# A change to a kernel

A Trainium2 kernel in raw Bass. Each change is traced through the code before it is run; then its result is given, and at the end why.

## The inputs

From the reference program:

~~~python
kernel_name = 'mk_metaformer_d2_conv_nhwc768_r4_4c4161'
~~~

The reference program's inputs, by name, type and shape:

~~~text
x: float32 [8, 16, 16, 192]
L0_conv_qkv_w: float32 [576, 192]
L0_conv_qkv_b: float32 [576]
L0_conv_proj_w: float32 [192, 192]
L0_conv_proj_b: float32 [192]
L0_conv_rel_pos_h: float32 [27, 16]
L0_conv_rel_pos_w: float32 [27, 16]
L0_ffn_in_weight: float32 [768, 192]
L0_ffn_in_bias: float32 [768]
L0_ffn_out_weight: float32 [768, 192]
L1_conv_w1: complex64 [4, 48, 48]
L1_conv_b1: complex64 [4, 48]
L1_conv_w2: complex64 [4, 48, 48]
L1_conv_b2: complex64 [4, 48]
L1_conv_Wb: float32 [192, 192]
L1_conv_bb: float32 [192]
L1_ffn_gate_w: float32 [8, 192]
L1_ffn_w1: float32 [8, 192, 768]
L1_ffn_b1: float32 [8, 768]
L1_ffn_w2: float32 [8, 768, 192]
L1_ffn_b2: float32 [8, 192]
~~~

## The kernel

This version passes the check below. Parts that the changes do not touch are left out, as marked.

~~~python
from contextlib import ExitStack
import concourse.bass as bass
from concourse import mybir
F32 = mybir.dt.float32
BF16 = mybir.dt.bfloat16
I32 = mybir.dt.int32
ALU = mybir.AluOpType
ACT = mybir.ActivationFunctionType
X = mybir.AxisListType.X
ds = bass.ds
P = 128
NIMG = 8
SIDE = 16
TOK = SIDE * SIDE
NTOK = NIMG * TOK
NT = NTOK // P
D = 192
C = 96
# ... lines 19 to 21 left out
HD = 16
# ... lines 23 to 32 left out
HID = 768
HT = HID // P
FREQ = SIDE * (SIDE // 2 + 1)
FT = FREQ // 2
# ... lines 37 to 39 left out
FREE = NE * CAP
GROUPS = NT // 4
DX = D + 4
XB = 4
W1W = HT * P + HT // 2 * P + HT
BIG = -1.0e30
DOWN, UP = 122144, 181376
# ... lines 47 to 55 left out
def metaformer(nc, a, out):
    with ExitStack() as ctx:
# ... lines 58 to 63 left out
        ps = ctx.enter_context(nc.psum_tensor("ps", [P, 8, 512], F32))
# ... lines 65 to 68 left out
        xs_d = dram("xs_d", (FREE + P, DX))
        x = sb("x", [P, NT, D])
        ident = sb("ident", [P, P])
# ... lines 72 to 111 left out
        def memory(offset, end):
            pos = [offset]
            def place(name, shape, dt=F32):
                t = nc.alloc_sbuf_tensor_at(name, shape, dt, offset=pos[0])
                size = 4
                for n in shape[1:]:
                    size *= n
                pos[0] += -(-size // 32) * 32
                assert pos[0] <= end
                return t
            return place
        w1e = sb("w1e", [P, NE, W1W])
        w2e = sb("w2e", [P, NE, HT, D])
        b2e = sb("b2e", [P, NE, D])
        up = memory(UP, 229376)
        ao = up("ao", [C + 1, 2, NTOK])
        wproj = up("wproj", [C + 1, 2, D])
        win = up("win", [P, W1W])
        wout = up("wout", [P, HT, D])
        xt = up("xt", [C + 1, 2, 512])
        wb = up("wb", [C + 1, 2, D])
        dft = up("dft", [P, 2, 2 * FREQ])
        idft = up("idft", [FT, 2, 2, TOK])
        aw1 = up("aw1", [C, 2, 3, C])
        aw2 = up("aw2", [C, 2, 2, 2, C])
        ab1 = up("ab1", [C, 2, 2])
        ab2 = up("ab2", [FT, 4 * C])
        down = memory(DOWN, UP)
        xn = down("xn", [P, 4, D])
        xf = down("xf", [C, 2, 2, 2, FREQ])
        y1 = down("y1", [C, 2, 2, 2, FREQ])
# ... lines 143 to 148 stand in the diff
        rev = down("rev", [P, 4, NE])
        step128 = down("step128", [P, NE, 40])
# ... lines 151 to 157 stand in the diff
        rstd4 = down("rstd4", [P, 4])
        g = {n: down("g_" + n, [P, 4, NE]) for n in
             ("logit", "sub", "exp", "prob", "eq", "one1", "one2", "rest", "both", "tot", "cum", "slot", "t")}
        v4 = {n: down("v_" + n, [P, 4]) for n in ("max", "sum", "rsum", "m1", "k1", "m2", "k2", "den", "rden",
                                                  "w1", "w2", "s1", "s2")}
        v8 = {n: down("e_" + n, [P, NE]) for n in ("next", "cnt", "padded", "end")}
        next_i = down("next_i", [P, NE], I32)
        above = down("above", [P, NE, 40])
        ended = down("ended", [P, 40, NE])
        tile = {n: down("tile_" + n, [P, 40]) for n in ("ended", "begin", "used", "inside", "slot", "expert", "rev")}
# ... lines 168 to 178 stand in the diff
        ys = over_ht("ys", [P, 2, D])
        yb = over_ht("yb", [P, D])
        names = ("spare_ok x_in0 x_in1 x_in2 x_in3 ident_in rel_in w1_in w2_in w3_in "
                 "stat_ok aggr_ok var_ok sd_ok rstd_ok ones_ok zero_ok "
                 "n1 t1 xt1_ok q1_ps k1_ps v1_ps q1_ok k1_ok v1_ok k1_out0 k1_out1 q1_out kp_out "
                 "rel_ps relh_ok relw_ok rel_out0 rel_out1 low_ok k1_low q1_low c_low0 c_low1 "
                 "const_in lb0 lb1 lf0 lf1 v_pair "
                 "m_ps m_red m_turned m_row_ok m_in t_ps t_exp pv o_zero o_tr o_rec o_nrm o_ok o_out o_last0 o_last1 "
# ... lines 187 to 197 stand in the diff
        def keys_stored(eng):
            for k in range(2):
                eng.wait_ge(s[f"k1_out{k}"], 1 + 16 * 4 * (NIMG // 2))
            eng.wait_ge(s["kp_out"], 64)
        def rel_copies(eng, copy, r):
            kind = r % 2
            out_ = rels[:, kind, :].rearrange("p (b t) -> p b t", b=NIMG)
            for j in range(4):
                eng.wait_ge(s["rel_ps"], 4 * r + j + 1)
                bank = ps[0:84, 4 * kind + j, :]
                if kind == 0:
                    rows = bank.rearrange("p (r x) -> p r x", r=4)
                    n = NIMG * WS
                    copy(out_[:, :, 4 * WS * j:4 * WS * (j + 1)].rearrange("p b (r w) -> p r b w", r=4),
                         rows[:, :, 0:n].rearrange("p r (b w) -> p r b w", b=NIMG), "relh_ok")
                    copy(out_[:, :, MAINC + 8 * j:MAINC + 8 * (j + 1)].rearrange("p b (r w) -> p r b w", r=4),
                         rows[:, :, n:P].rearrange("p r (b w) -> p r b w", b=NIMG), "relh_ok")
                else:
                    cols = bank.rearrange("p (r b h) -> p r b h", r=4, b=NIMG)
                    full = out_[:, :, 0:MAINC].rearrange("p b (h w) -> p w b h", w=WS)
                    if j < 3:
                        copy(full[:, 4 * j:4 * j + 4], cols, "relw_ok")
                    else:
                        copy(full[:, 12:14], cols[:, 0:2], "relw_ok")
# ... lines 222 to 229 left out
        def _(sp):
            for name in from_one:
                sp.sem_inc(s[name], 1)
# ... lines 233 to 236 left out
            sp.dma_start(ident[:], a["ident"]).then_inc(s["ident_in"], 16)
# ... lines 238 to 248 left out
            sp.dma_start(xs_d[FREE:, :], a["free_rows"]).then_inc(s["free_in"], 16)
            with sp.Fori(0, NIMG // 2) as it:
                for u in range(2):
                    sp.wait_ge(s["k1_low"], 1 + 2 * it + u + 1)
                    for gq in range(2):
                        sp.dma_start(k_d[0][gq * C:(gq + 1) * C, ds(PAD0 + KBLK * u + it * (2 * KBLK), KBLK)],
                                     kst[:, u, gq, :]).then_inc(s[f"k1_out{u}"], 16)
                        sp.dma_start(k_d[1][gq * C:(gq + 1) * C, ds(PAD0 + KBLK * u + it * (2 * KBLK), KBLK)],
# ... lines 257 to 274 left out
            def load_pair(p, n, low, queries_keys=True, positions=True):
                Q, K = (qb, kb) if low else (qa, ka)
                for e in range(2):
                    r = e * HALF
                    sq = s[("lb" if low else "lf") + str(n)]
                    if queries_keys:
                        sp.dma_start(Q[r:r + HD, n, :], q_d[low][ds(HD * e + 2 * HD * p, HD), :]).then_inc(sq, 16)
                        sp.dma_start(K[r:r + HD, n, :], k_d[low][ds(HD * e + 2 * HD * p, HD), :]).then_inc(sq, 16)
                    if positions:
                        for kind in range(2):
                            sp.dma_start(Q[r + HD + WS * kind:r + HD + WS * (kind + 1), n, :],
                                         rel_d[low][kind][ds(WS * e + 2 * WS * p, WS), :]).then_inc(sq, 16)
# ... lines 287 to 347 left out
            for k in range(2):
                sp.wait_ge(s["o_ok"], 1 + 2 * (NPAIR - 1) + k + 1)
                for par in range(2):
                    for e in range(2):
                        r = HALF * par + 32 * e
                        rows = slice(C - 2 * HD + HD * e, C - HD + HD * e)
                        dst = ao[rows, 1, 4 * TOK * k:4 * TOK * (k + 1)].rearrange("p (q par t) -> p q par t", q=2, par=2)
# ... lines 355 to 359 left out
            for dst, name in ((gate, "gate"), (tri, "tri"), (rev, "rev"), (step128, "step128"),
                              (scan0, "scan0"), (first_slot, "first_slot"), (places, "places")):
# ... lines 362 to 367 left out
            sp.dma_start(out[0:NT].rearrange("t p d -> p t d"), x[:]).then_inc(s["res_out"], 16)
            sp.dma_start(out[NT], a["free_rows"][:, 0:D]).then_inc(s["res_out"], 16)
            sp.wait_ge(s["g_run"], GROUPS + 1)
            for e in range(NE):
                first = sp.value_load(next_i[0:1, e:e + 1], min_val=0, max_val=FREE - P)
                sp.dma_start(xs_d[ds(first, P), :], a["free_rows"]).then_inc(s["free_in"], 16)
            def first_slot_of(j):
                return sp.value_load(tile_slot[0:1, ds(j, 1)], min_val=0, max_val=FREE)
            def load_rows(j, b, first=None):
                if first is None:
                    first = first_slot_of(j)
                sp.dma_start(xs[:, b, :], xs_d[ds(first, P), :]).then_inc(s[f"xs_in{b}"], 16)
            sp.wait_ge(s["g_tab"], 2)
            firsts = [first_slot_of(j) for j in range(XB)]
            sp.wait_ge(s["free_in"], 16 * (NE + 1))
            sp.wait_ge(s["sc"], 16 * 2 * NT)
# ... lines 384 to 386 left out
            with sp.Fori(0, rounds) as it:
                for u in range(XB):
                    sp.wait_ge(s["e_ys"], 1 + XB * it + u + 1)
                    load_rows(XB * it + XB + u, u)
            for j in range(XB * (rounds + 1), NTILE):
                sp.wait_ge(s["e_ys"], 1 + j - XB + 1)
                load_rows(j, j % XB)
        @block.gpsimd
        def _(pool):
# ... lines 396 to 412 left out
            def values(p, nbuf):
                for lo, hi, rows in ((0, 2 * NIMG, 98), (2 * NIMG, 3 * NIMG + 1, P)):
                    nc.gpsimd.tensor_copy(
                        vp[0:rows, nbuf, lo:hi, :, 0:HD],
                        v_all[0:rows, lo:hi, ds(p * 32, 32)].rearrange("p k (e d) -> p k e d", e=2)
# ... lines 418 to 426 left out
                pool.wait_ge(s["ones_ok"], lates[0])
            keys_stored(pool)
            pool.wait_ge(s["q1_out"], 64)
            for k in range(2):
                pool.wait_ge(s[f"rel_out{k}"], 64)
            late_op(nc.gpsimd.memset(ao[C:C + 1, :, :], 1.0))
            late_op(nc.gpsimd.memset(xt[C:C + 1, :, :], 1.0))
            for dst, name in ((wproj, "wproj"), (wb, "wb")):
                nc.gpsimd.dma_start(dst[0:C], a[name][0:C]).then_inc(s["w2_in"], 16)
                nc.gpsimd.dma_start(dst[C:C + 1], a[name][C:C + 1]).then_inc(s["w2_in"], 16)
            for dst, name in ((win, "win"), (wout, "wout"), (dft, "dft"), (idft, "idft"), (ab1, "ab1")):
                nc.gpsimd.dma_start(dst[:], a[name]).then_inc(s["w2_in"], 16)
            nc.gpsimd.dma_start(aw1[:, :, 0:2, :], a["aw1"]).then_inc(s["w2_in"], 16)
            nc.gpsimd.dma_start(aw2[:, :, 0, :, :], a["aw2"]).then_inc(s["w2_in"], 16)
            nc.gpsimd.dma_start(aw2[:, :, 1, 1, :], a["aw2"][:, :, 0, :]).then_inc(s["w2_in"], 16)
            nc.gpsimd.dma_start(ab2[:], a["ab2"].broadcast_to([FT, 4 * C])).then_inc(s["w2_in"], 16)
            pool.wait_ge(s["w2_in"], 16 * 13)
            late_op(nc.gpsimd.tensor_scalar(aw1[:, :, 2, :], aw1[:, :, 1, :], -1.0, None, ALU.mult))
            late_op(nc.gpsimd.tensor_scalar(aw2[:, :, 1, 0, :], aw2[:, :, 0, 1, :], -1.0, None, ALU.mult))
            with pool.Fori(0, NPAIR // 2 - 1) as it:
                for nbuf in range(2):
                    pool.wait_ge(s["pv"], 1 + 10 * it + 5 * nbuf + 5)
                    values(2 * it + 2 + nbuf, nbuf)
            for k in range(2):
# ... lines 451 to 466 stand in the diff
                pool.wait_ge(s["e_ys"], 1 + j + 1)
                if j:
                    pool.wait_ge(s["added"], 16 * j)
                nc.gpsimd.indirect_dma_start(
                    acc, bass.IndirectOffsetOnAxis(ap=place_i[:, j % 2:j % 2 + 1], axis=0), ys[:, j % 2, :], None,
                    compute_op=ALU.add).then_inc(s["added"], 16)
            pool.wait_ge(s["added"], 16 * NTILE)
        @block.scalar
        def _(act):
            def copy(dst, src, done):
                nc.scalar.activation(dst, src, ACT.Copy).then_inc(s[done], 1)
            prepared = [0]
            def prepare(func):
                prepared[0] += 1
                nc.scalar.activation(spare[:, prepared[0]:prepared[0] + 1], spare[:, 0:1], func)
            act.wait_ge(s["spare_ok"], 1)
            prepare(ACT.Sqrt)
            parts = [0]
            def deviation(lo, hi):
                parts[0] += 1
                act.wait_ge(s["var_ok"], parts[0])
                nc.scalar.activation(rstd[:, lo:hi], rstd[:, lo:hi], ACT.Sqrt).then_inc(s["sd_ok"], 1)
            act.wait_ge(s["zero_ok"], 4)
            deviation(0, 4)
# ... lines 491 to 493 left out
            def queries(i, u, first):
                act.wait_ge(s["q1_ps"], i + 1)
                copy(qt[:, :, ds(first, TOK)], ps[0:C, 2, :].rearrange("p (g t) -> p g t", g=2), "q1_ok")
            turned_image(0, 0)
            deviation(4, NT)
            with act.Fori(0, NIMG // 2 - 1) as it:
# ... lines 500 to 530 left out
            with act.Fori(0, NPAIR // 2 - 1) as it:
# ... lines 532 to 543 left out
            def gelus(it):
                for m in range(HT):
                    act.wait_ge(s["h_ps"], it * (HT // 2) + m // 2 + 1)
                    if m == 0:
                        act.wait_ge(s["f_ps"], 1 + it * 2)
                    nc.scalar.activation(ht[:, m, :], ps[:, 2 + m % 4, :], ACT.Gelu,
                                         bias=win[:, W1W - HT + m:W1W - HT + m + 1]).then_inc(s["h_ok"], 1)
            def spectrum(it, chunks=(0, 1)):
                for k in [2 * c + i for c in chunks for i in range(2)]:
                    act.wait_ge(s["a_x"], 1 + it * 4 + k + 1)
                    copy(xf[:, k // 2, k % 2, :, :].rearrange("p r f -> p (r f)"), ps[0:C, 2 + k, 0:2 * FREQ], "a_xf")
            def rectified(it):
                for k in range(4):
                    act.wait_ge(s["a_p1"], it * 4 + k + 1)
                    nc.scalar.activation(y1[:, k // 2, k % 2, :, :].rearrange("p i f -> p (i f)"),
                                         ps[0:C, 2 + k, 0:2 * FREQ], ACT.Relu,
# ... lines 560 to 570 left out
            def mixing(it):
                spectrum(it, (0,))
                root(it - 1)
                act.wait_ge(s["a_out"], 1 + it * 2)
                turned_tokens(it + GROUPS)
# ... lines 576 to 586 left out
            for it in range(GROUPS - 1):
                gelus(it)
                turned_hidden(it + 1)
            gelus(GROUPS - 1)
# ... lines 591 to 594 left out
            turned_tokens(GROUPS)
            spectrum(0)
            rectified(0)
            with act.Fori(1, GROUPS - 1) as it:
                mixing(it)
            mixing(GROUPS - 1)
            root(GROUPS - 1)
            turned_rows(GROUPS - 1)
            prepare(ACT.Exp)
            exponentials(GROUPS - 1)
            prepare(ACT.Gelu)
            def gelu(j, u):
                act.wait_ge(s["e_h"], j + 1)
                for m in range(HT):
                    nc.scalar.activation(hts[:, u, m, :], ps[:, 1 + 2 * u + m % 2, m // 2 * P:(m // 2 + 1) * P],
                                         ACT.Gelu, bias=wst[:, u, W1W - HT + m:W1W - HT + m + 1]).then_inc(s["e_g"], 1)
# ... lines 611 to 616 left out
            with act.Fori(0, (NTILE - 3) // XB) as it:
# ... lines 618 to 624 left out
        def _(dve):
            def stats(t):
                nc.vector.bn_stats(stat[:, ds(t, 1), :], x[:, ds(t, 1), :]).then_inc(s["stat_ok"], 1)
            mvf = mv[:].rearrange("p t k -> p (t k)")
            def normal(dst, t):
                return nc.vector.tensor_scalar(dst, x[:, ds(t, 1), :], mvf[:, ds(t * 2, 1)], rstd[:, ds(t, 1)],
                                               ALU.subtract, ALU.mult)
# ... lines 632 to 661 left out
            def keys_values(i, u, outs, t2):
# ... lines 663 to 669 left out
                nc.vector.tensor_copy(v_all[0:98, ds(t2, 2), :],
                                      ps[0:98, 5, 0:2 * D].rearrange("p (k d) -> p k d", k=2)).then_inc(s["v1_ok"], 1)
                dve.wait_ge(s["v1_ps"], t2 + 2)
                nc.vector.tensor_copy(v_all[:, ds(i + 2 * NIMG, 1), :], ps[:, 6:7, 0:D]).then_inc(s["v1_ok"], 1)
            with dve.Fori(0, NIMG // 2 - 1) as it:
# ... lines 675 to 758 left out
            def carry_wait():
                nc.vector.tensor_copy(carry4[:], ident[0:1, 0:1])
            def onto_residual(t, bank, made, group_tile=None):
                xi = x[:, ds(t, 2), :]
# ... lines 763 to 767 left out
                for k in range(2):
                    if group_tile is None:
                        stats(t + k)
                    else:
                        nc.vector.bn_stats(st4[:, group_tile + k, :], x[:, ds(t + k, 1), :]).then_inc(s["n_stat"], 1)
# ... lines 773 to 791 left out
            with dve.Fori(0, GROUPS - 1) as it:
# ... lines 793 to 797 left out
            dve.wait_ge(s["t4"], 1 + GROUPS)
            normals(0)
            residual("f_ps", NT // 2, GROUPS - 1)
            variances(3, NT - 4, NT, 1e-6)
            inv_std(NT - 4, NT)
            def biases(it):
                for k in range(4):
                    dve.wait_ge(s["a_p2"], it * 4 + k + 1)
                    nc.vector.tensor_tensor(y2[:, k // 2, k % 2, :], ps[0:FT, 2 + k, 0:4 * C], ab2[:], ALU.add
                                            ).then_inc(s["a_y2"], 1)
            tt, red = nc.vector.tensor_tensor, nc.vector.tensor_reduce
            chain = [0]
            def link(group, ins):
                chain[0] += 1
                ins.then_inc(s["gchain"], 1)
                dve.wait_ge(s["gchain"], LINKS * group + chain[0])
            def per8(v):
                return v.unsqueeze(2).broadcast_to([P, 4, NE])
            def flat(v):
                return v[:].rearrange("p t e -> p (t e)")
            def by_expert(v):
                return flat(v).rearrange("p (e t) -> p e t", e=NE)
            def mixed(it):
                for k in range(2):
                    dve.wait_ge(s["a_out"], 1 + it * 2 + k + 1)
                    onto_residual(it * 4 + 2 * k, 6 + k, NT + it * 2 + k, 2 * k)
                dve.wait_ge(s["n_stat"], 4 * it + 4)
                carry_wait()
                for k in range(4):
# ... lines 827 to 843 stand in the diff
                link(group, red(v4["max"][:], g["logit"][:], X, ALU.max))
                link(group, tt(g["sub"][:], g["logit"][:], per8(v4["max"][:]), ALU.subtract))
                dve.wait_ge(s["g_exp"], group + 1)
                link(group, red(v4["sum"][:], g["exp"][:], X, ALU.add))
                link(group, nc.vector.reciprocal(v4["rsum"][:], v4["sum"][:]))
                link(group, tt(g["prob"][:], g["exp"][:], per8(v4["rsum"][:]), ALU.mult))
                def pick(p_, m, k_, one):
                    link(group, red(v4[m][:], g[p_][:], X, ALU.max))
                    link(group, tt(g["eq"][:], g[p_][:], per8(v4[m][:]), ALU.is_equal))
                    link(group, tt(g["t"][:], g["eq"][:], rev[:], ALU.mult))
                    link(group, red(v4[k_][:], g["t"][:], X, ALU.max))
                    link(group, tt(g[one][:], rev[:], per8(v4[k_][:]), ALU.is_equal))
                pick("prob", "m1", "k1", "one1")
                link(group, nc.vector.scalar_tensor_tensor(g["rest"][:], g["one1"][:], -2.0, g["prob"][:],
                                                           ALU.mult, ALU.add))
                pick("rest", "m2", "k2", "one2")
                tt(g["both"][:], g["one1"][:], g["one2"][:], ALU.add).then_inc(s["g_both"], 1)
                link(group, tt(v4["den"][:], v4["m1"][:], v4["m2"][:], ALU.add))
                link(group, nc.vector.tensor_scalar(v4["den"][:], v4["den"][:], 1e-9, None, ALU.add))
# ... lines 863 to 872 stand in the diff
                link(group, nc.vector.tensor_tensor_scan(flat(g["cum"]), scan0[:].rearrange("p e t -> p (e t)"),
                                                         flat(g["tot"]), 0.0, ALU.mult, ALU.add))
                link(group, tt(flat(g["t"]), flat(g["cum"]), flat(g["tot"]), ALU.subtract))
                link(group, tt(g["slot"][:], by_expert(g["t"]).rearrange("p e t -> p t e"),
                               v8["next"][:].unsqueeze(1).broadcast_to([P, 4, NE]), ALU.add))
                link(group, tt(g["slot"][:], g["slot"][:],
                               ps[:, 1, 0:4 * NE].rearrange("p (t e) -> p t e", e=NE), ALU.add))
# ... lines 880 to 886 stand in the diff
                token_rows(it - 1)
                if more:
                    dve.wait_ge(s["a_x"], 1 + it * 4 + 4)
                    normals(it + 1)
                choices(it - 1)
                biases(it)
                slots(it - 1)
                mixed(it)
            dve.wait_ge(s["w2_in"], 16 * 13)
            dve.wait_ge(s["moe_in"], 16 * 7)
            nc.vector.tensor_copy(v8["next"][:], first_slot[:])
            dve.wait_ge(s["a_x"], 1 + 4)
# ... lines 899 to 910 stand in the diff
                ins.then_inc(s["tchain"], 1)
                dve.wait_ge(s["tchain"], steps[0])
            dve.wait_ge(s["g_run"], GROUPS)
            nc.vector.tensor_copy(next_i[:], v8["next"][:]).then_inc(s["g_run"], 1)
            step(tt(v8["cnt"][:], v8["next"][:], first_slot[:], ALU.subtract))
            step(tt(above[:], v8["cnt"][:].unsqueeze(2).broadcast_to([P, NE, 40]), step128[:], ALU.is_gt))
            step(red(v8["padded"][:], above[:], X, ALU.add))
            step(nc.vector.tensor_scalar(v8["padded"][:], v8["padded"][:], float(P), None, ALU.mult))
            step(nc.vector.tensor_tensor_scan(v8["end"][:], ones[:, 0:NE], v8["padded"][:], 0.0, ALU.mult, ALU.add))
            ends = v8["end"][:].unsqueeze(1).broadcast_to([P, 40, NE])
            step(tt(ended[:], ends, step128[:].rearrange("p e j -> p j e"), ALU.is_le))
            step(red(tile["ended"][:], ended[:], X, ALU.add))
            step(nc.vector.tensor_scalar(tile["expert"][:], tile["ended"][:], float(NE - 1), None, ALU.min))
            nc.vector.tensor_copy(texp_i[:], tile["expert"][:]).then_inc(s["g_tab"], 1)
            step(tt(ended[:], ended[:], ends, ALU.mult))
            step(red(tile["begin"][:], ended[:], X, ALU.max))
            step(tt(tile["inside"][:], step128[:, 0, :], tile["begin"][:], ALU.subtract))
            step(nc.vector.tensor_scalar(tile["used"][:], tile["ended"][:], float(NE), None, ALU.is_lt))
            step(tt(tile["inside"][:], tile["inside"][:], tile["used"][:], ALU.mult))
            step(nc.vector.scalar_tensor_tensor(tile["slot"][:], tile["ended"][:], float(CAP), tile["inside"][:],
                                                ALU.mult, ALU.add))
            nc.vector.tensor_copy(tile_slot[:], tile["slot"][:]).then_inc(s["g_tab"], 1)
            step(nc.vector.tensor_scalar(tile["rev"][:], tile["expert"][:], -1.0, float(NE), ALU.mult, ALU.add))
            dve.wait_ge(s["g_tab"], 2)
            dve.wait_ge(s["w3_in"], 16 * (2 * NE + 1))
            def weights(j, u, gelus):
                e = dve.value_load(texp_i[0:1, ds(j, 1)], min_val=0, max_val=NE - 1)
                if gelus is not None:
                    dve.wait_ge(s["e_g"], gelus)
                nc.vector.tensor_copy(wst[:, u, :], w1e[:, ds(e, 1), :].rearrange("p o w -> p (o w)")
                                      ).then_inc(s["e_wc"], 1)
            def result(j, b, u, adds):
                e = dve.value_load(texp_i[0:1, ds(j, 1)], min_val=0, max_val=NE - 1)
                dve.wait_ge(s["e_y"], j + 1)
                nc.vector.tensor_tensor(yb[:], ps[:, 5, 0:D], b2e[:, ds(e, 1), :].rearrange("p o d -> p (o d)"),
# ... lines 946 to 949 left out
                nc.vector.scalar_tensor_tensor(wrow[:, 0:1], xs[:, b, D + 3:D + 4], tile["rev"][:, ds(j, 1)],
                                               xs[:, b, D + 2:D + 3], ALU.is_equal, ALU.mult).then_inc(s["e_wd"], 1)
                dve.wait_ge(s["e_wd"], j + 1)
                tt(wrow[:, 1:2], wrow[:, 0:1], xs[:, b, D + 1:D + 2], ALU.add).then_inc(s["e_w"], 1)
                dve.wait_ge(s["e_w"], j + 1)
                nc.vector.tensor_scalar(ys[:, u, :], yb[:], wrow[:, 1:2], None, ALU.mult).then_inc(s["e_ys"], 1)
            for j in range(2):
                weights(j, j, None)
            for j in range(XB):
                weights(j + 2, j % 2, HT * (j + 1))
                result(j, j, j % 2, j - 1 if j >= 2 else None)
            with dve.Fori(1, NTILE // XB) as it:
                for u in range(XB):
                    weights(XB * it + u + 2, u % 2, HT * (XB * it + u + 1))
                    result(XB * it + u, u, u % 2, XB * it + u - 1)
            for j in range(XB * (NTILE // XB), NTILE):
                if j + 2 < NTILE:
                    weights(j + 2, j % 2, HT * (j + 1))
                result(j, j % XB, j % 2, j - 1)
        @block.tensor
        def _(pe):
# ... lines 971 to 976 left out
            def turn_image(i, u, first=False):
# ... lines 978 to 980 left out
                for k in range(2):
                    for c in range(2):
                        last = nc.tensor.transpose(ps[0:C, u, c * TOK + k * P:c * TOK + (k + 1) * P],
                                                   xn1[:, u, k, c * C:(c + 1) * C], ident[:])
# ... lines 985 to 1006 left out
            with pe.Fori(0, NIMG // 2 - 1) as it:
# ... lines 1008 to 1071 left out
            def max_turn(p, n):
                pe.wait_ge(s["m_red"], 20 * p + 20)
                pe.wait_ge(s["m_row_ok"], 2 * p)
                for q in range(2):
                    nc.tensor.transpose(ps[0:16, MAX_BANKS[2], 98 * q:98 * q + 98], negm[0:98, n, 16 * q:16 * q + 16],
                                        ident[0:98, 0:98])
                nc.tensor.transpose(ps[0:8, MAX_BANKS[2], 2 * P:3 * P], nege[:, n, :], ident[:]).then_inc(s["m_turned"], 1)
# ... lines 1079 to 1172 left out
            def project(i, bank):
                for k in range(2):
                    last = two(ps[:, bank, k * D:(k + 1) * D], lambda c: ao[:, c, ds(i * TOK + k * P, P)],
                               lambda c: wproj[:, c, :])
                last.then_inc(s["p_ps"], 1)
            def turn(src):
                for c in range(2):
                    for k in range(4):
                        last = nc.tensor.transpose(ps[0:C, c, k * P:(k + 1) * P], src[:, k, c * C:(c + 1) * C], ident[:])
# ... lines 1182 to 1187 left out
            for i in range(NIMG):
                if i % 4 == 0:
                    pe.wait_ge(s[f"o_last{i // 4}"], 64)
                if i >= 4:
                    pe.wait_ge(s["res"], 1 + i - 3)
                project(i, 2 + i % 4)
            def tokens_normal(group):
                pe.wait_ge(s["n4"], group * 4 + 4)
            def turn_hidden(src):
                for c in range(2):
                    for k in range(4):
                        last = nc.tensor.transpose(ps[:, c, k * P:(k + 1) * P], src[:, k, 64 * c:64 * c + P], ident[:])
                last.then_inc(s["t4"], 1)
            def hidden_layer(it):
                pe.wait_ge(s["xt4_ok"], it * 2 + 2)
                for i in range(HT // 2):
                    if i == 2:
                        pe.wait_ge(s["h_ok"], it * HT + 2)
                    banks = [2 + (2 * i + q) % 4 for q in range(2)]
                    for q in range(2):
                        m = 2 * i + q
                        mm(ps[:, banks[q], :], win[:, m * P:(m + 1) * P], xh[:, 1 - q, :], start=True, stop=False)
                    for q in range(2):
                        half = (HT + i) * P
# ... lines 1212 to 1222 stand in the diff
            tokens_normal(0)
            turn_hidden(xn)
# ... lines 1225 to 1239 stand in the diff
                    c, i = k // 2, k % 2
                    for q in range(2):
                        last = mm(ps[0:C, 2 + k, 0:2 * FREQ], xn[:, 2 * i + q, c * C:(c + 1) * C], dft[:, q, :],
                                  start=(q == 0), stop=(q == 1))
                    last.then_inc(s["a_x"], 1)
            def mix(k):
                for c in range(2):
                    rows = C + c
                    mm(ps[:, 6 + k // 2, (k % 2) * D:(k % 2 + 1) * D], xt[0:rows, c, k * P:(k + 1) * P],
                       wb[0:rows, c, :], start=(c == 0), stop=False)
            def first_layer(it, c):
                for part in range(2):
                    k = 2 * c + part
                    if part == 0:
                        pe.wait_ge(s["a_xf"], it * 4 + 2 * c + 2)
                    dst = ps[0:C, 2 + k, 0:2 * FREQ]
                    mm(dst, aw1[:, c, part, :], xf[:, c, :, 0, :], start=True, stop=False)
                    mm(dst, aw1[:, c, (2, 0)[part], :], xf[:, c, :, 1, :], start=False, stop=True).then_inc(s["a_p1"], 1)
            def second_layer(it):
                pe.wait_ge(s["xt4_ok"], 2 * GROUPS + it * 2 + 2)
                pe.wait_ge(s["res"], 1 + NT + it * 2)
                for k in (0, 2):
                    mix(k)
                pe.wait_ge(s["a_y1"], it * 4 + 4)
                for k in range(4):
                    i, f = k // 2, k % 2
                    for c in range(2):
                        for r in range(2):
                            last = mm(ps[0:FT, 2 + k, c * 2 * C:(c + 1) * 2 * C], y1[:, c, r, i, f * FT:(f + 1) * FT],
                                      aw2[:, c, r, :, :], start=(r == 0), stop=(r == 1))
                    last.then_inc(s["a_p2"], 1)
            def inverse(it, i):
                for k in (2 * i, 2 * i + 1):
                    q = k % 2
                    if q == 0:
                        pe.wait_ge(s["a_y2"], 1 + it * 4 + 2 * i + 2)
                    else:
                        mix(k)
                    for f in range(2):
                        for r in range(2):
                            last = mm(ps[:, 6 + i, q * D:(q + 1) * D], idft[:, f, r, q * P:(q + 1) * P],
                                      y2[:, i, f, :].rearrange("p (c r d) -> p c r d", c=2, r=2)[:, :, r, :],
# ... lines 1282 to 1292 stand in the diff
                for k in range(4):
                    for c in range(2):
                        last = mm(ps[:, 0, k * NE:(k + 1) * NE], xtm[:, c, k * P:(k + 1) * P], gate[:, c, :],
                                  start=(c == 0), stop=(c == 1))
                last.then_inc(s["g_ps"], 1)
            def ranks(group):
                pe.wait_ge(s["g_both"], group + 1)
                both = g["both"][:].rearrange("p t e -> p (t e)")
                mm(ps[:, 1, 0:4 * NE], tri[:], both, start=True, stop=True).then_inc(s["g_rank"], 1)
                mm(ps[:, 1, 4 * NE:8 * NE], ones[:], both, start=True, stop=True).then_inc(s["g_rank"], 1)
            def mixing(it, more):
                forward(it)
                first_layer(it, 0)
                pe.wait_ge(s["xt4_ok"], 2 * GROUPS + it * 2 + 2)
                turn_rows(it - 1)
                first_layer(it, 1)
                gates(it - 1)
                second_layer(it)
                ranks(it - 1)
                inverse(it, 0)
                if more:
                    tokens_normal(GROUPS + 1 + it)
                    pe.wait_ge(s["g_slot"], 2 * it)
                    turn(xn)
                inverse(it, 1)
            pe.wait_ge(s["h_ok"], GROUPS * HT)
            pe.wait_ge(s["moe_in"], 16 * 7)
            pe.wait_ge(s["xz"], 1)
            forward(0)
            first_layer(0, 0)
            first_layer(0, 1)
            second_layer(0)
            inverse(0, 0)
# ... lines 1326 to 1335 stand in the diff
            pe.wait_ge(s["w3_in"], 16 * (2 * NE + 1))
            def turn_x(j, u, loaded):
                pe.wait_ge(s[f"xs_in{u}"], loaded)
                pe.wait_ge(s["e_xt"], j)
                for c in range(2):
                    last = nc.tensor.transpose(ps[:, 0, c * P:(c + 1) * P], xs[:, u, 64 * c:64 * c + P], ident[:])
                last.then_inc(s["e_t"], 1)
            def first(j, u, gelus):
                pe.wait_ge(s["e_wc"], j + 1)
                pe.wait_ge(s["e_xt"], j + 1)
                if gelus is not None:
                    pe.wait_ge(s["e_g"], gelus)
                def hidden(m):
                    return ps[:, 1 + 2 * u + m % 2, m // 2 * P:(m // 2 + 1) * P]
                for m in range(HT):
                    mm(hidden(m), wst[:, u, m * P:(m + 1) * P], xst[:, 1 - m % 2, :], start=(m < 2), stop=False,
                       skip_group_check=True)
                for m in range(HT):
                    r = slice(64 * (m % 2), 64 * (m % 2) + 64)
                    half = (HT + m // 2) * P
                    last = mm(hidden(m), wst[r, u, half:half + P], xst[r, m % 2, :], start=False, stop=True,
                              skip_group_check=True)
                last.then_inc(s["e_h"], 1)
            def second(j, u):
                e = pe.value_load(texp_i[0:1, ds(j, 1)], min_val=0, max_val=NE - 1)
                pe.wait_ge(s["e_g"], HT * (j + 1))
                pe.wait_ge(s["e_ys"], 1 + j)
                for k in range(HT):
                    last = mm(ps[:, 5, 0:D], hts[:, u, k, :], w2e[:, ds(e, 1), k, :], start=(k == 0), stop=(k == HT - 1))
# ... lines 1365 to 1371 left out
            with pe.Fori(0, (NTILE - 3) // XB) as it:
                for u in range(XB):
                    j = XB * it + u + 2
                    first(j, u % 2, HT * (XB * it + u + 1))
                    turn_x(XB * it + u + 3, (u + 3) % XB, it * 16 + 16 * (1 + (u + 3) // XB))
                    second(XB * it + u + 1, (u + 1) % 2)
            first(NTILE - 1, (NTILE - 1) % 2, HT * (NTILE - 2))
            second(NTILE - 2, (NTILE - 2) % 2)
            second(NTILE - 1, (NTILE - 1) % 2)
def constants():
# ... lines 1382 to 1409 left out
    spec = np.fft.rfftn(eye, axes=(1, 2), norm="ortho").reshape(TOK, FREQ)
    dft = np.concatenate([spec.real, spec.imag], 1)[order].astype(np.float32)
    fe = np.eye(FREQ).reshape(FREQ, SIDE, SIDE // 2 + 1)
    inv = [np.fft.irfftn(fe * z, s=(SIDE, SIDE), axes=(1, 2), norm="ortho").reshape(FREQ, TOK)[:, order]
# ... lines 1414 to 1418 left out
    free_rows = np.zeros((P, DX), np.float32)
    free_rows[:, D] = NTOK + np.arange(P)
    return {
        "ident": np.eye(P, dtype=np.float32),
        "kconst": kconst, "qconst": qconst,
        "dft": dft.reshape(2, P, 2 * FREQ).transpose(1, 0, 2),
# ... lines 1425 to 1430 left out
        "places": np.arange(NTOK, dtype=np.float32).reshape(NT, P).T,
# ... lines 1432 to 1445 left out
def packed(w, b):
    import numpy as np
    cols = w.reshape(D, HT, P)
    full = [cols[64:, m] if m % 2 == 0 else cols[:P, m] for m in range(HT)]
    half = [np.concatenate([cols[:64, m], cols[P:, m + 1]]) for m in range(0, HT, 2)]
    return np.concatenate(full + half + [b.reshape(HT, P).T], 1)
# ... lines 1452 to 1458 left out
def layout(v):
# ... lines 1460 to 1469 left out
    arr["wout"] = v["L0_ffn_out_weight"].reshape(HT, P, D).transpose(1, 0, 2)
# ... lines 1471 to 1473 left out
    w1, w2 = parts(np.ascontiguousarray(v["L1_conv_w1"])), parts(np.ascontiguousarray(v["L1_conv_w2"]))
    arr["aw1"], arr["aw2"] = (
        np.stack([np.stack([diagonal(w[2 * c:2 * c + 2, :, :, r]) for r in range(2)], 1) for c in range(2)], 1)
        for w in (w1, w2))
# ... lines 1478 to 1482 left out
    arr["w2e"] = v["L1_ffn_w2"].reshape(NE, HT, P, D).transpose(2, 0, 1, 3)
# ... lines 1484 to 1499 left out
~~~

## The check

Each version is built for the chip and then run in the instruction-level simulator with its race detector on. The run must end, and the outputs must be finite and agree with the reference within bounds. A version can fail by a data race, a semaphore race, a deadlock, NaN or inf, wrong values, a read of memory that it has not written, or a refusal by the build. The simulator fills memory that was never written with NaN and refuses most reads of bytes that still belong to an earlier tile.

## Change 1, to the kernel above

~~~diff
--- before.py
+++ after.py
@@ -143,6 +143,9 @@
         y2 = down("y2", [FT, 2, 2, 4 * C])
         ht = down("ht", [P, HT, 512])
         xh = down("xh", [P, 2, 512])
+        xh_at = DOWN + 4 * (4 * D + 2 * 4 * 2 * FREQ + 2 * 4 * 2 * FREQ + 16 * C + HT * 512)
+        over_xh = memory(xh_at, xh_at + 4 * 2 * 512)
+        ht_end = memory(xh_at - 2 * 4 * 4 * DX, xh_at)
         gate = down("gate", [C, 2, NE])
         tri = down("tri", [P, P])
         ones = down("ones", [P, P])
@@ -151,7 +154,7 @@
         scan0 = down("scan0", [P, NE, 4])
         first_slot = down("first_slot", [P, NE])
         places = down("places", [P, NT])
-        slot_i = [down(f"slot_i{k}", [P, 2, 4], I32) for k in range(2)]
+        slot_i = [down(f"slot_i{k}", [P, 2, 4], I32) for k in range(GROUPS)]
         place_i = down("place_i", [P, 2], I32)
         st4 = down("st4", [P, 4, 6])
         mv4 = down("mv4", [P, 4, 2])
@@ -168,11 +171,12 @@
         tile_slot = down("tile_slot_i", [P, 40], I32)
         texp_i = down("texp_i", [P, 40], I32)
         wrow = down("wrow", [P, 2])
-        rows = [down(f"rows{k}", [P, 4, DX]) for k in range(2)]
+        rows3 = down("rows3", [P, 4, DX])
         carry4 = down("carry4", [1, 1])
         xtm = down("xtm", [C, 2, 512])
         xst = down("xst", [P, 2, P])
-        over_ht = memory(DOWN + 4 * 4 * D, DOWN + 4 * (4 * D + 2 * 4 * 2 * FREQ + 2 * 4 * 2 * FREQ + 16 * C + HT * 512))
+        rows = [over_xh("rows0", [P, 4, DX])] + [ht_end(f"rows{k}", [P, 4, DX]) for k in (1, 2)] + [rows3]
+        over_ht = memory(DOWN + 4 * 4 * D, xh_at - 2 * 4 * 4 * DX)
         xs = over_ht("xs", [P, XB, DX])
         wst = over_ht("wst", [P, 2, W1W])
         hts = over_ht("hts", [P, 2, HT, P])
@@ -187,11 +191,11 @@
                  "ao_in p_ps res n4 t4 xt4_ok h_ps h_ok f_ps "
                  "a_x a_xf a_p1 a_y1 a_p2 a_y2 a_out moe_in xz "
                  "n_stat n_aggr n_var n_sd n_inv g_n g_t g_xt g_ps gchain g_exp g_both g_col g_rank g_run g_slot g_tab sc "
-                 "scattered tchain free_in res_out "
+                 "tchain free_in res_out "
                  "xs_in0 xs_in1 xs_in2 xs_in3 e_t e_xt e_wc e_h e_g e_y e_yb e_place e_wd e_w e_ys added")
         s = {n: sem(n) for n in names.split()}
         from_one = ("xt1_ok q1_ok k1_ok k1_low v1_ok t1 k1_out0 k1_out1 o_ok t_exp pv o_out res t4 f_ps "
-                    "a_x a_y2 a_out scattered e_ys").split()
+                    "a_x a_y2 a_out e_ys").split()
         block = ctx.enter_context(nc.Block())
         def rel_done(eng, r):
             eng.wait_ge(s[("relh_ok", "relw_ok")[r % 2]], (8, 5)[r % 2] * (r // 2 + 1))
@@ -451,16 +455,13 @@
                 pool.wait_ge(s[f"o_last{k}"], 64)
             nc.gpsimd.memset(ones[:], 1.0).then_inc(s["xz"], 1)
             for group in range(GROUPS):
-                last = group == GROUPS - 1
                 pool.wait_ge(s["g_slot"], 2 * group + 2)
                 pool.wait_ge(s["g_col"], 4 * group + 4)
                 for t in range(4):
                     for k in range(2):
                         nc.gpsimd.indirect_dma_start(
-                            xs_d[:, :], bass.IndirectOffsetOnAxis(ap=slot_i[last][:, k, t:t + 1], axis=0),
-                            rows[last][:, t, :], None).then_inc(s["sc"], 16)
-                pool.wait_ge(s["sc"], 128 * (group + 1))
-                pool.sem_inc(s["scattered"], 1)
+                            xs_d[:, :], bass.IndirectOffsetOnAxis(ap=slot_i[group][:, k, t:t + 1], axis=0),
+                            rows[group][:, t, :], None).then_inc(s["sc"], 16)
             pool.wait_ge(s["res_out"], 32)
             acc = out.rearrange("t p d -> (t p) d")
             for j in range(NTILE):
@@ -827,17 +828,15 @@
                     nc.vector.bn_aggr(mv4[:, k, :], st4[:, k, :]).then_inc(s["n_aggr"], 1)
                 dve.wait_ge(s["n_aggr"], 4 * it + 4)
                 nc.vector.tensor_scalar(rstd4[:], mv4[:, :, 1], 1e-5, None, ALU.add).then_inc(s["n_var"], 1)
-            def token_rows(group, last=False):
+            def token_rows(group):
                 dve.wait_ge(s["n_sd"], group + 1)
                 nc.vector.reciprocal(rstd4[:], rstd4[:]).then_inc(s["n_inv"], 1)
-                if not last:
-                    dve.wait_ge(s["scattered"], 1 + group)
                 dve.wait_ge(s["n_inv"], group + 1)
                 for k in range(4):
-                    nc.vector.tensor_scalar(rows[last][:, k:k + 1, 0:D], x[:, ds(group * 4 + k, 1), :], mv4[:, k, 0:1],
+                    nc.vector.tensor_scalar(rows[group][:, k:k + 1, 0:D], x[:, ds(group * 4 + k, 1), :], mv4[:, k, 0:1],
                                             rstd4[:, k:k + 1], ALU.subtract, ALU.mult).then_inc(s["g_n"], 1)
-                nc.vector.tensor_copy(rows[last][:, :, D], places[:, ds(group * 4, 4)]).then_inc(s["g_col"], 1)
-            def choices(group, last=False):
+                nc.vector.tensor_copy(rows[group][:, :, D], places[:, ds(group * 4, 4)]).then_inc(s["g_col"], 1)
+            def choices(group):
                 chain[0] = 0
                 dve.wait_ge(s["g_ps"], group + 1)
                 link(group, nc.vector.tensor_copy(flat(g["logit"]), ps[:, 0, 0:4 * NE]))
@@ -863,10 +862,10 @@
                 link(group, nc.vector.reciprocal(v4["rden"][:], v4["den"][:]))
                 link(group, tt(v4["w1"][:], v4["m1"][:], v4["rden"][:], ALU.mult))
                 link(group, tt(v4["w2"][:], v4["m2"][:], v4["rden"][:], ALU.mult))
-                nc.vector.tensor_copy(rows[last][:, :, D + 1], v4["w2"][:]).then_inc(s["g_col"], 1)
-                tt(rows[last][:, :, D + 2], v4["w1"][:], v4["w2"][:], ALU.subtract).then_inc(s["g_col"], 1)
-                nc.vector.tensor_copy(rows[last][:, :, D + 3], v4["k1"][:]).then_inc(s["g_col"], 1)
-            def slots(group, last=False):
+                nc.vector.tensor_copy(rows[group][:, :, D + 1], v4["w2"][:]).then_inc(s["g_col"], 1)
+                tt(rows[group][:, :, D + 2], v4["w1"][:], v4["w2"][:], ALU.subtract).then_inc(s["g_col"], 1)
+                nc.vector.tensor_copy(rows[group][:, :, D + 3], v4["k1"][:]).then_inc(s["g_col"], 1)
+            def slots(group):
                 dve.wait_ge(s["g_rank"], 2 * group + 2)
                 link(group, nc.vector.tensor_copy(by_expert(g["tot"]),
                                                   ps[:, 1, 4 * NE:8 * NE].rearrange("p (t e) -> p e t", e=NE)))
@@ -880,7 +879,7 @@
                 for k, one in enumerate(("one1", "one2")):
                     link(group, tt(g["t"][:], g["slot"][:], g[one][:], ALU.mult))
                     link(group, red(v4[f"s{k + 1}"][:], g["t"][:], X, ALU.add))
-                    nc.vector.tensor_copy(slot_i[last][:, k, :], v4[f"s{k + 1}"][:]).then_inc(s["g_slot"], 1)
+                    nc.vector.tensor_copy(slot_i[group][:, k, :], v4[f"s{k + 1}"][:]).then_inc(s["g_slot"], 1)
                 tt(v8["next"][:], v8["next"][:], by_expert(g["cum"])[:, :, 3], ALU.add).then_inc(s["g_run"], 1)
                 assert chain[0] == LINKS
             def mixing(it, more):
@@ -899,12 +898,12 @@
             normals(1)
             biases(0)
             mixed(0)
-            with dve.Fori(1, GROUPS - 1) as it:
+            for it in range(1, GROUPS - 1):
                 mixing(it, True)
             mixing(GROUPS - 1, False)
-            token_rows(GROUPS - 1, True)
-            choices(GROUPS - 1, True)
-            slots(GROUPS - 1, True)
+            token_rows(GROUPS - 1)
+            choices(GROUPS - 1)
+            slots(GROUPS - 1)
             steps = [0]
             def step(ins):
                 steps[0] += 1
@@ -1212,11 +1211,12 @@
                         r = slice(64 * q, 64 * q + 64)
                         last = mm(ps[:, banks[q], :], win[r, half:half + P], xh[r, q, :], start=False, stop=True)
                     last.then_inc(s["h_ps"], 1)
-                pe.wait_ge(s["h_ok"], it * HT + HT)
                 pe.wait_ge(s["res"], 1 + NT // 2 + it * 2)
-            def output_layer(half):
+            def output_layer(it, half):
                 for k in (2 * half, 2 * half + 1):
                     for m in range(HT):
+                        if k == 0:
+                            pe.wait_ge(s["h_ok"], it * HT + m + 1)
                         last = mm(ps[:, 6 + half, (k % 2) * D:(k % 2 + 1) * D], ht[:, m, k * P:(k + 1) * P],
                                   wout[:, m, :], start=(m == 0), stop=(m == HT - 1))
                 last.then_inc(s["f_ps"], 1)
@@ -1225,15 +1225,15 @@
             pe.wait_ge(s["res"], 1 + NT // 2)
             for it in range(GROUPS - 1):
                 hidden_layer(it)
-                output_layer(0)
+                output_layer(it, 0)
                 tokens_normal(it + 1)
                 turn_hidden(xn)
-                output_layer(1)
+                output_layer(it, 1)
             hidden_layer(GROUPS - 1)
-            output_layer(0)
+            output_layer(GROUPS - 1, 0)
             tokens_normal(GROUPS)
             turn(xn)
-            output_layer(1)
+            output_layer(GROUPS - 1, 1)
             def forward(it):
                 pe.wait_ge(s["a_y2"], 1 + it * 4)
                 for k in range(4):
@@ -1282,11 +1282,11 @@
                                       start=False, stop=(f == 1 and r == 1))
                     if q == 1:
                         last.then_inc(s["a_out"], 1)
-            def turn_rows(group, own=False):
+            def turn_rows(group):
                 pe.wait_ge(s["g_n"], 4 * group + 4)
                 for c in range(2):
                     for k in range(4):
-                        last = nc.tensor.transpose(ps[0:C, c, k * P:(k + 1) * P], rows[own][:, k, c * C:(c + 1) * C], ident[:])
+                        last = nc.tensor.transpose(ps[0:C, c, k * P:(k + 1) * P], rows[group][:, k, c * C:(c + 1) * C], ident[:])
                 last.then_inc(s["g_t"], 1)
             def gates(group):
                 pe.wait_ge(s["g_xt"], 2 * group + 2)
@@ -1326,10 +1326,10 @@
             tokens_normal(GROUPS + 1)
             turn(xn)
             inverse(0, 1)
-            with pe.Fori(1, GROUPS - 1) as it:
+            for it in range(1, GROUPS - 1):
                 mixing(it, True)
             mixing(GROUPS - 1, False)
-            turn_rows(GROUPS - 1, True)
+            turn_rows(GROUPS - 1)
             gates(GROUPS - 1)
             ranks(GROUPS - 1)
             pe.wait_ge(s["g_tab"], 1)
~~~

### Trace

1. Hunks in order.
   - 143: adds `xh_at` and the allocators `over_xh` and `ht_end`.
   - 151: `slot_i` grows from 2 to GROUPS copies.
   - 168: two `rows` tensors in `down` become `rows3` there, with rows0 over `xh` and rows1/rows2 at the end of `ht`; `over_ht` gets a lower end.
   - 187: semaphore `scattered` goes, also from `from_one`.
   - 451: pool loses its per-group `sc` wait and the `sem_inc`, and indexes by `group`.
   - 827, 863, 880: DVE indexes `rows` and `slot_i` by `group`; the wait on `scattered` goes.
   - 899, 1326: the DVE and PE `Fori(1, GROUPS - 1)` become Python loops.
   - 1212, 1225: the `h_ok` wait moves from the end of `hidden_layer` into `output_layer`, one per m.
   - 1282: `turn_rows` is indexed by `group`.

2. Constants: NTOK = 2048, NT = 16, GROUPS = 4, FREQ = 144, FT = 72, DX = 196, HT = 6, W1W = 768 + 384 + 6 = 1158.

3. Does `xh_at` hit `xh`? Bytes from DOWN: xn 3072, xf 4608, y1 4608, y2 4·384·4 = 6144, ht 12288, sum 30720. The formula gives 4·(768 + 1152 + 1152 + 1536 + 3072) = 30720, so `xh_at` = 152864. Every size is a multiple of 32. rows0 takes 4·196·4 = 3136 of the 4096 bytes of xh. `ht_end` starts at 152864 − 6272 = 146592, and two tensors of 3136 end exactly at 152864, so `assert pos[0] <= end` holds.

4. Does `over_ht` still fit? It spans 125216 to 146592, 21376 bytes. xs 3136, wst 9264 padded to 9280, hts 6144, ys 1536, yb 768: total 20864. The spare is 512 bytes; yb ends at 146080, below rows1. No expert-phase buffer overlaps rows. In `down`, 64 bytes are added and 3136 removed, so its total shrinks.

5. Who used rows0's bytes before? `hidden_layer` reads `xh` on PE for groups 0 to 3, and the ACT copies feeding it precede those reads through `xt4_ok`. The first write of rows0 is `token_rows(0)` in DVE's `mixing(1, True)`, after `mixed(0)`, which waits `a_out >= 1 + 0 + k + 1`. Those increments sit on matmuls of `inverse(0, ...)`, issued on PE after all hidden layers. The Trainium skill's TensorE page states that matmuls start and complete in program order. The increment therefore covers the earlier reads of xh.

6. Who used the bytes of rows1 and rows2? They start 6016 bytes into `ht`, near the end of m = 2, and run through m = 5. The gelus write ht; PE waits `h_ok` before reading it; its last reader is `output_layer(3, 1)`. rows1 is first written in DVE's mixing(2), rows2 in mixing(3), both after `a_out` from layer 1. ACT gelu → `h_ok` → PE → `a_out` → DVE closes both the write and read hazards. The printed later uses of layer 1 touch xf, y1, y2, xt and xn, not ht or xh. The body of `turned_tokens` is left out, but `mix` reads its tokens from `xt`, which lies in `up`.

7. Are the group indices Python ints? `token_rows(it - 1)`, `choices(it - 1)` and `slots(it - 1)` run on DVE, with it = 1, 2 from `range(1, GROUPS - 1)` and 3 from the direct call. The groups are 0, 1, 2, then the final calls give 3. PE `turn_rows` takes the same sequence, pool has a Python range. `rows` is ordered [rows0, rows1, rows2, rows3], so no register reaches a list index. ACT keeps its Fori, and the printed part of its `mixing` indexes neither list.

8. Does unrolling disturb the `gchain` counts? `choices` sets `chain[0] = 0`, `link` waits `LINKS * group + chain[0]`, and `slots` asserts `chain[0] == LINKS`. For group 1 the count begins at LINKS + 1, as the register form computed. `biases(it)` between them does not call link. The chain is intact.

9. What did `scattered` protect? Only reuse of the single rows and slot_i copies while scatters still read them. Each group now has its own 3136-byte rows and 32-byte slot_i. No printed instruction writes rows[g] or slot_i[g] again after group g. Both the wait and the increments are gone, and the name is gone from `names` and `from_one`, so no key lookup or stranded wait remains.

10. Are scatter sources complete before the scatter? Per group `g_col` rises 1 in token_rows and 3 in choices, so `4 * group + 4` means columns D to D+3 are written. Columns 0:D carry `g_n`; PE waits `4 * group + 4` of it before transposing, and the path through `g_ps` reaches choices and later `g_slot`. Both slot copies give `2 * group + 2`. All 196 columns are written before pool reads them.

11. Is `sc` still sound with 32 scatters in flight? There are 4·8 DMAs of 16, total 512, and SP waits `16 * 2 * NT` = 512 before loading xs. The DMA page warns that an intermediate value of a shared semaphore does not tell which bytes have landed; after the change no wait names an intermediate value of `sc`. The full total can be met only when every DMA has landed.

12. Can unordered scatters collide in DRAM? Each slot is a running count per expert plus rank, with `v8["next"]` advanced after each group, so rows are distinct. SP's free rows start at `next_i`, taken after `g_run` reaches GROUPS + 1, past all assigned rows of that expert; they are therefore disjoint from groups 0 to 2 as from group 3. The value of CAP is left out, but the addresses do not change. Loads from xs_d also wait for `free_in` and `sc`.

13. Does the moved `h_ok` wait cover every ht read? For k = 0, m = 0..5, PE waits it·6 + m + 1 before reading ht[:, m]. For it = 0: 1 to 6; it = 3: 19 to 24. k = 1 follows with all six already waited, and half 1 comes later on the same queue. `hidden_layer(it + 1)` rewrites banks 2 to 5 only after the m = 5 wait, so the ACT reads are finished.

14. Could that new placement deadlock or collide in PSUM? gelu m needs `h_ps >= it*3 + m//2 + 1`, and all three increments are issued before output_layer. The m = 0 wait, `f_ps >= 1 + 2*it`, concerns the previous group. PE then writes bank 6 while ACT reads banks 2 to 5. The `res` wait for banks 6 and 7 remains. In-group waits do not alter start/stop flags. No cycle and no shared bank.

15. Do the unrolled waits on PE and DVE still meet their counts? PE mixing(1) needs `g_n >= 4` from token_rows(0), which DVE reaches after `n_sd >= 1`. PE's `g_slot >= 2 * it` before `turn(xn)` needs slots(it − 1), which depends on ranks issued earlier on PE. Removing `scattered` only drops an edge.

16. No fault was found. The riskiest new access is `token_rows` writing rows0 over xh and rows1/2 over ht; it closes with `dve.wait_ge(s["a_out"], 1 + it * 2 + k + 1)` in `mixed`. A small doubt remains over left-out bodies. The forecast is a pass.

Verdict before the run: it passes the check (chance of passing: 90 in 100).

### Result

The version read memory that it had not written, or went out of bounds.

~~~text
RuntimeError: Attempt to read data for sbuf tensor e_next_109 (id: 105) accessed memory that's potentially conflicting with
  - rows0_130 (line 115, 
~~~

## Trying a fix

The message says that a read of `e_next_109` (id 105), the tensor `v8["next"]`, meets bytes that `rows0_130` may own; line 115 is the allocation in `place`. The added `xh_at` counts `2 * 4 * 2 * FREQ` = 2304 elements each for `xf` and `y1`, whose shapes give 2 * 2 * 2 * 144 = 1152. It is 9216 bytes too high: `DOWN` + 39936 instead of `DOWN` + 30720. Step 3 used the right sizes but not the printed formula. `xh` ends at `DOWN` + 34816; with a likely NE of 8, the tensors between it and `e_next` take 5120 bytes, so `rows0` starts exactly on `e_next`. `rows1` and `rows2` are displaced too. The repair must supply the true offset; `over_xh`, `ht_end` and `over_ht` all derive from `xh_at`, so its one line suffices.

~~~diff
--- before.py
+++ after.py
@@ -144,5 +144,5 @@
         ht = down("ht", [P, HT, 512])
         xh = down("xh", [P, 2, 512])
-        xh_at = DOWN + 4 * (4 * D + 2 * 4 * 2 * FREQ + 2 * 4 * 2 * FREQ + 16 * C + HT * 512)
+        xh_at = DOWN + 4 * (4 * D + 2 * 4 * FREQ + 2 * 4 * FREQ + 16 * C + HT * 512)
         over_xh = memory(xh_at, xh_at + 4 * 2 * 512)
         ht_end = memory(xh_at - 2 * 4 * 4 * DX, xh_at)
~~~

`xh_at` becomes 152864, the start of `xh`. `rows0` then fills 3136 of its 4096 bytes, and `rows1` and `rows2` end there inside `ht`. The lowered end of `over_ht` leaves 21376 bytes for 20864, so its assertion holds. The new overlaps are ordered by the `a_out` waits in `mixed`. The remaining risk is a left-out late use of `ht` or `xh`, or an ordering fault with more scatters in flight; a pass is more likely. Chance of passing: 86 in 100.

The patched version passed the check.

The run confirms that the corrected `xh_at` removes the conflict; the patched version was not run on a chip. It cures the fault: `rows0` now lies over `xh`, and `rows1` and `rows2` over the end of `ht`, with no added wait and no part of the change given up. The patch has one line, and all three placements follow from it. The run does not prove the formula for other shapes.

## Why change 1 failed

The deciding rule is in the code: `place` allocates at the offset given, and for `over_xh` and `ht_end` its assert compares only with an end derived from the same `xh_at`, so a wrong base passes. In the kernel before the change the doubled terms set only the upper bound of `over_ht` and placed nothing, so they did no harm. On a chip the token values would replace the slot bases, so scatters would get wrong rows (not run).

The trace in hindsight. Step 3 is the error: "The formula gives 4·(768 + 1152 + 1152 + 1536 + 3072) = 30720". It put the declared size of `xf` and `y1` in place of each printed `2 * 4 * 2 * FREQ`.

Its comfort in the assert was empty too, since offset and end of `over_xh` and `ht_end` both move with `xh_at`.

Steps 4, 5, 6, 9 and 16 inherit the wrong base. In the failing version rows1 and rows2 span 155808 to 162080, across the end of `xh` and the constants and routing buffers after it, and `over_ht` ended at 155808 rather than 146592. The 20864-byte sum holds in both layouts; the 21376-byte span, its spare and the lifetime arguments describe the patched version.

Step 9's claim that nothing rewrites rows[g] or slot_i[g] fails there, since rows0 shares bytes with the `e_` buffers and rows2, by the sum that takes NE as 8 (its line is left out), covers the `slot_i` copies. Step 12 relied on `v8["next"]` surviving.

To carry over. When a hand-computed offset places a buffer over another, evaluate each printed term with numbers and compare it with the declared sizes before it. A formula inherited from a loose upper bound may be wrong without having mattered.
